# A change to a kernel

A Trainium2 kernel in Tile. Each change is traced through the code before it is run; then its result is given, and at the end why.

## The inputs

The reference program's inputs, by name, type and shape:

~~~text
L0_attn_x: float32 [16, 256, 128]
L0_attn_Wq: float32 [128, 128]
L0_attn_Wk: float32 [128, 128]
L0_attn_Wv: float32 [128, 128]
L0_attn_Wo: float32 [128, 128]
L0_ffn_Wr: float32 [8, 128]
L0_ffn_A: float32 [8, 64, 128]
L0_ffn_Bw: float32 [8, 128, 64]
L1_attn_Wq: float32 [128, 128]
L1_attn_Wk: float32 [128, 128]
L1_attn_Wv: float32 [128, 256]
L1_attn_Wg: float32 [128, 256]
L1_attn_Wo: float32 [256, 128]
L1_attn_gn_weight: float32 [64]
L1_ffn_Wqkv: float32 [6, 128, 3072]
L1_ffn_q_scale: float32 [6, 64]
L1_ffn_k_scale: float32 [6, 64]
L1_ffn_Wo: float32 [6, 1024, 128]
L1_ffn_ln_g: float32 [6, 128]
L1_ffn_ln_b: float32 [6, 128]
L1_ffn_W1: float32 [6, 128, 682]
L1_ffn_b1: float32 [6, 682]
L1_ffn_W2: float32 [6, 341, 128]
L1_ffn_b2: float32 [6, 128]
~~~

## The kernel

This version passes the check below. Parts that the changes do not touch are left out, as marked.

~~~python
import math
from contextlib import ExitStack
from functools import partial
import numpy as np
import concourse.bass as bass
import concourse.tile as tile
from concourse import mybir
from concourse._compat import with_exitstack
F32 = mybir.dt.float32
AF = mybir.ActivationFunctionType
ALU = mybir.AluOpType
AX = mybir.AxisListType
P = 128
NSEQ, T, D = 16, 256, 128
NPAIR = NSEQ // 2
# ... lines 16 to 20 left out
DEPTH, H2, D2, WIN = 6, 16, 64, 32
INNER = H2 * D2
FF = int(D * 4 * 2 / 3)
FFC = [(0, 128), (128, 128), (256, FF - 256)]
XW = WIN + T + 1
NVEC = 9
NRING = 8
def _tables():
# ... lines 29 to 33 left out
    qi = i[:, None] % WIN
    col = np.arange(2 * WIN)[None, :]
    band = (col >= qi) & (col <= qi + WIN)
    first = band & ((i[:, None] >= WIN) | (col >= WIN))
    band = np.where(np.stack([first, band], 1), 0.0, NEG)
# ... lines 39 to 50 left out
    for g in gam:
        for kt in range(2):
            rel = np.arange(kt * P, T)[None, :] - (kt * P + i)[:, None]
            rows.append(np.where(rel >= 0, g ** np.maximum(rel, 0), 0.0))
# ... lines 55 to 58 left out
    sc = base[:, None] ** ((t - T // 2) / (WIN // 2))[None, :]
# ... lines 60 to 62 left out
    tabs = np.stack([cos, sin]).transpose(3, 0, 1, 2, 4).reshape(WIN, -1)
    c["rot2"] = np.tile(tabs, (4, 1))
    e = np.arange(WIN)
    head, blk = e // 8, e % 8
    b8 = np.arange(8)
    gather = (i[:, None, None] // WIN == head[None, None, :]) & (blk[None, None, :] == b8[None, :, None])
# ... lines 69 to 72 left out
    before = (e[None, :] < e[:, None]).astype(np.float64).reshape(1, -1)
    c["before"] = np.broadcast_to(before, (P, NE * NE))
    return {k: np.ascontiguousarray(v, dtype=np.float32) for k, v in c.items()}
_EARLY = ["mask0", "rcos", "rsin", "decay", "expand", "before"]
_LATE = ["ident", "band", "gather"]
@with_exitstack
def kernel_body(ctx: ExitStack, tc: tile.TileContext, a: dict, widths: dict, out: bass.AP):
# ... lines 80 to 82 left out
    const = ctx.enter_context(tc.tile_pool(name="const", bufs=1))
    xres = ctx.enter_context(tc.tile_pool(name="xres", bufs=1))
    psum = dict(space=bass.MemoryType.PSUM)
    dram = ctx.enter_context(tc.tile_pool(name="dram", bufs=1, space=bass.MemoryType.DRAM))
    def bank(pool, name):
        return pool.tile([P, 512], F32, tag=pool.name, name=name)
    def load_consts(pool, names, array):
        whole = pool.tile([P, sum(widths[n] for n in names)], F32, name=f"c_{names[0]}")
        nc.scalar.dma_start(out=whole, in_=array)
        got, at = {}, 0
        for n in names:
            got[n] = whole[:, at : at + widths[n]]
            at += widths[n]
        return got
    c = load_consts(const, _LATE, a["late"])
# ... lines 98 to 101 left out
        ps = bank(ps_tr, f"tr_{name}")
# ... lines 103 to 105 left out
    def norm_stats(wk, src, name):
# ... lines 107 to 116 left out
        nc.gpsimd.tensor_tensor(nb, mv[:, :, 0], rs, ALU.mult)
        nc.gpsimd.tensor_scalar(nb, nb, -1.0, None, ALU.mult)
        return rs, nb
    def norm_apply(wk, src, rs, nb, name):
        kind = name[0] if name[0] == "a" else int(name[1:]) % 2
        z = wk.tile([P, 4, D], F32, tag=f"ln_z{kind}", bufs=1, name=f"z_{name}")
        for k in range(4):
            nc.scalar.activation(z[:, k, :], src[:, k, :], AF.Identity, bias=nb[:, k : k + 1], scale=rs[:, k : k + 1])
        return z
    class Pair:
        def __init__(self, g):
            self.g, self.pe, self.on = g, {}, None
        def prepare(self, w, wk):
# ... lines 130 to 141 stand in the diff
                nat = wk.tile([P, 512], F32, tag=f"a_{name}", bufs=1, name=f"nat_{name}{g}")
                nc.scalar.mul(nat, ps, scale)
                to = headed[name][g % 2]
                nc.sync.dma_start(out=to, in_=nat)
# ... lines 146 to 152 stand in the diff
            for k in range(4):
                nc.tensor.matmul(
                    ps[:, k * P : (k + 1) * P], lhsT=zT[:, k * P : (k + 1) * P], rhs=w["wv"], start=True, stop=True
                )
            self.vals = w["vals"]
            nc.scalar.copy(
                self.vals.rearrange("t k h d -> t (k h) d")[:, :, 0:D0], ps.rearrange("t (n d) -> t n d", d=D0)
            )
        def scores(self, s, ch):
            g, qT, kT = self.g, self.qT, self.kT
            self.ps = ps_s.tile([P, 4, 512], F32, tag="s", name=f"sa{g}_{s}{ch}")
            for tt in range(2):
                q0 = s * T + tt * P
                for r in range(4):
                    rows = slice(32 * r, 32 * r + 32)
                    nc.tensor.matmul(
                        self.ps[:, r, P : 3 * P] if tt else self.ps[:, r, 0:P],
                        lhsT=qT[rows, ch, q0 : q0 + P],
                        rhs=kT[rows, ch, s * T : s * T + (tt + 1) * P],
                        start=True,
                        stop=True,
                    )
        def maxima(self, w, wk, s, ch, r):
            for tt in range(2):
                cols = slice(P, 3 * P) if tt else slice(0, P)
                junk = wk.tile([P, 2 * P], F32, tag="a_junk", name=f"junk{self.g}_{s}{ch}{r}{tt}")
                nc.vector.tensor_tensor_reduce(
                    out=junk[:, 0 : (tt + 1) * P],
                    in0=self.ps[:, r, cols],
                    in1=w["mask0"][:, cols],
                    scale=-1.0,
                    scalar=-NEG,
                    op0=ALU.add,
                    op1=ALU.min,
                    accum_out=w["less"][s][:, tt, ch, r, D0 : D0 + 1],
                )
        def turn(self, w, s, ch):
            self.mt = bank(ps_tr, f"mt{self.g}_{s}{ch}")
            for tt in range(2):
# ... lines 192 to 228 left out
        def outputs(self, wk, s, ch):
# ... lines 230 to 233 left out
            pe = [self.pe.pop((s, ch, half)) for half in range(2)]
            for kt in range(2):
                for r in range(4):
                    e = pe[r // 2][:, :, r % 2, :]
                    nc.tensor.matmul(
                        ps[32 * r : 32 * r + 32, kt * P : T],
                        lhsT=self.vals[:, 2 * s + kt, 4 * ch + r, :],
                        rhs=e[:, 2, :] if kt else e[:, 0:2, :],
                        start=(kt == 0),
                        stop=(kt == 1),
                    )
            nc.scalar.copy(self.oT[:, ch, :], ps[:, 0:T])
        def divide(self, wk, s):
            g, oT = self.g, self.oT
            if s == 0:
                self.on = wk.tile([P, 4, D], F32, tag="a_on", bufs=1, name=f"on{g}")
            on = self.on
            for tt in range(2):
                ps = bank(ps_tr, f"ta{g}_{s}{tt}")
                for ch in range(4):
                    nc.tensor.transpose(ps[:, ch * P : (ch + 1) * P], oT[:, ch, tt * P : (tt + 1) * P], ident)
                def over(ps=ps, tt=tt):
                    p3 = ps.rearrange("t (h d) -> t h d", d=32)
                    rec = wk.tile([P, H0, 1], F32, tag="a_rec", name=f"rec{g}_{s}{tt}")
                    nc.vector.reciprocal(rec, p3[:, :, D0 : D0 + 1])
                    nc.vector.tensor_tensor(
                        on[:, 2 * s + tt, :].rearrange("t (h d) -> t h d", h=H0),
                        p3[:, :, 0:D0],
                        rec.to_broadcast([P, H0, D0]),
                        ALU.mult,
                    )
                yield over
        def project(self, w, wk):
# ... lines 267 to 279 stand in the diff
    def mixture(g, w, wk):
# ... lines 281 to 293 stand in the diff
        nc.tensor.matmul(pl[0:2, 0:NE], lhsT=zT[:, 0:512:T], rhs=w["wr"], start=True, stop=True)
        gate = small(NE, "gate")
        lg = small(NE, "lg")
        nc.scalar.copy(lg, pl[0:2, 0:NE])
        def choose():
            mine = lg[:, :, None].to_broadcast([2, NE, NE])
            other = lg[:, None, :].to_broadcast([2, NE, NE])
            gt, eq = small(NE * NE, "gt"), small(NE * NE, "eq")
            gt3 = gt.rearrange("p (e f) -> p e f", e=NE)
            eq3 = eq.rearrange("p (e f) -> p e f", e=NE)
            nc.vector.tensor_tensor(gt3, other, mine, ALU.is_gt)
            nc.vector.tensor_tensor(eq3, other, mine, ALU.is_equal)
            nc.vector.tensor_tensor(eq, eq, w["before"][0:2, :], ALU.mult)
            nc.vector.tensor_tensor(gt, gt, eq, ALU.add)
            rank, chosen = small(NE, "rank"), small(NE, "chosen")
            nc.vector.tensor_reduce(rank, gt3, AX.X, ALU.add)
            nc.vector.tensor_scalar(chosen, rank, TOPK - 0.5, None, ALU.is_lt)
            mx, ex, sm = small(1, "mx"), small(NE, "ex"), small(1, "sm")
            nc.vector.tensor_reduce(mx, lg, AX.X, ALU.max, negate=True)
            nc.scalar.activation(ex, lg, AF.Exp, bias=mx)
            nc.vector.tensor_tensor(ex, ex, chosen, ALU.mult)
# ... lines 315 to 327 stand in the diff
                pe[:, 2 * ch : 2 * ch + 2],
                lhsT=w["expand"][0:NE, ch * P : (ch + 1) * P],
                rhs=gT,
                start=True,
                stop=True,
            )
        gcol = wk.tile([P, 4, 2], F32, tag="m_gcol", name=f"gcol{g}")
        nc.scalar.copy(gcol.rearrange("p c s -> p (c s)"), pe[:, 0:8])
# ... lines 336 to 343 stand in the diff
                nc.tensor.matmul(
                    pm[:, s * P : (s + 1) * P],
                    lhsT=wag[:, s, ch, :],
                    rhs=w["wb"][:, ch, :],
                    start=(ch == 0),
                    stop=(ch == 3),
# ... lines 350 to 372 stand in the diff
            for tt in range(2):
                at = s * T + tt * P
                nc.tensor.matmul(
                    ps[:, tt * T : (tt + 1) * T], lhsT=zT[:, at : at + P], rhs=w["wqk"], start=True, stop=True
                )
            t1 = wk.tile([P, 512], F32, tag="r_t1", name=f"t1r{g}_{s}")
            t1s.append(t1)
            def rotate(ps=ps, t1=t1, s=s):
                t2 = wk.tile([P, 512], F32, tag="r_t2", bufs=1, name=f"t2r{g}_{s}")
                nc.vector.tensor_tensor(t1, ps, w["rcos"], ALU.mult)
                half = "p (n s d) -> p n s d"
                nc.vector.tensor_tensor(
                    t2.rearrange(half, s=2, d=DK1 // 2),
                    ps.rearrange(half, s=2, d=DK1 // 2)[:, :, ::-1, :],
                    w["rsin"].rearrange(half, s=2, d=DK1 // 2),
                    ALU.mult,
                )
                nc.gpsimd.tensor_tensor(t1, t1, t2, ALU.add)
            yield rotate
        v = wk.tile([P, 4, 2 * D], F32, tag="r_v", bufs=1, name=f"vr{g}")
        gs = wk.tile([P, 4, 2 * D], F32, tag="r_g", bufs=1, name=f"gr{g}")
        def gated(k):
            ps = bank(ps_tr, f"pvg{g}_{k}")
            nc.tensor.matmul(ps, lhsT=zT[:, k * P : (k + 1) * P], rhs=w["wvg"], start=True, stop=True)
            nc.scalar.activation(gs[:, k, :], ps[:, 2 * D : 4 * D], AF.Tanh, scale=0.5)
            nc.scalar.copy(v[:, k, :], ps[:, 0 : 2 * D])
            return partial(
                nc.vector.scalar_tensor_tensor, gs[:, k, :], gs[:, k, :], 1.0, ps[:, 2 * D : 4 * D], ALU.add, ALU.mult
            )
        qks = []
        for k in range(4):
            yield gated(k)
            if k % 2:
                s = k // 2
                qk = wk.tile([P, 2, 2, P], F32, tag="r_qk", name=f"qk{g}_{s}")
# ... lines 408 to 414 stand in the diff
            for kt in range(2):
                for n in range(2):
                    rows = slice(DK1 * (2 * h2 + n), DK1 * (2 * h2 + n + 1))
                    nc.tensor.matmul(
                        pss[n][:, T : T + P] if kt else pss[n][:, 0:T],
                        lhsT=qks[s][rows, kt, 1, :],
                        rhs=qks[s][rows, 1, 0, :] if kt else qks[s][rows, :, 0, :],
                        start=True,
                        stop=True,
                    )
            def decayed():
                for n in range(2):
                    h = 2 * h2 + n
                    at = wk.tile([P, T + P], F32, tag="r_at", bufs=6, name=f"at{g}_{s}_{h}")
                    nc.vector.tensor_tensor(
                        at, pss[n][:, 0 : T + P], w["decay"][:, h * (T + P) : (h + 1) * (T + P)], ALU.mult
# ... lines 431 to 434 left out
        def weighed(s, tt):
# ... lines 436 to 447 left out
            if tt == 0:
                os_.append(
                    (
                        wk.tile([P, 2, T], F32, tag="r_o", name=f"ro{g}_{s}"),
                        wk.tile([P, 2, T], F32, tag="r_sq", bufs=1, name=f"sq{g}_{s}"),
                    )
                )
            ob, sq = os_[s]
            nc.scalar.activation(sq[:, tt, :], o[:, 0:T], AF.Square)
            nc.scalar.copy(ob[:, tt, :], o[:, 0:T])
            nc.gpsimd.tensor_tensor(ob[:, tt, :], ob[:, tt, :], gs[:, 2 * s + tt, :], ALU.mult)
        def normed(s):
            ob, sq = os_[s]
            ms = wk.tile([P, 8], F32, tag="r_ms", name=f"ms{g}_{s}")
            nc.vector.tensor_reduce(ms, sq.rearrange("p t (n d) -> p (t n) d", d=DV1), AX.X, ALU.add)
            nc.vector.tensor_scalar(ms, ms, 1.0 / DV1, EPS, ALU.mult, ALU.add)
            nc.gpsimd.tensor_tensor(ms, ms, mhalf[:, 0:8], ALU.pow)
            on = wk.tile([P, 4, P], F32, tag="r_on", name=f"onr{g}_{s}")
            nc.gpsimd.tensor_tensor(
                on.rearrange("p a (n d) -> p (a n) d", d=DV1),
                ob.rearrange("p t (n d) -> p (t n) d", d=DV1),
                ms[:, :, None].to_broadcast([P, 8, DV1]),
                ALU.mult,
            )
            ons.append(on)
        oT = wk.tile([P, 2, 512], F32, tag="r_oT", bufs=1, name=f"oTr{g}")
        yield raw(0, 0)
# ... lines 475 to 497 stand in the diff
                nc.tensor.matmul(
                    y[:, k * P : (k + 1) * P],
                    lhsT=oT[:, ch, k * P : (k + 1) * P],
                    rhs=w["wo1"][:, ch, :],
# ... lines 502 to 522 stand in the diff
        nc.gpsimd.memset(xt[:, :, 0 : WIN + 1], 0.0)
        xs.append(xt)
    def xs_halves(g, s):
        return (xs[g][0:64, s, WIN : WIN + T], xs[g][64:128, s, WIN + 1 : WIN + 1 + T])
    scaled = [dram.tile([P, 2, 2, 2, T], F32, name=f"rot{l}") for l in range(DEPTH)]
    def scale_tables(pool):
        qks = pool.tile([P, DEPTH, 2, 2], F32, tag="qks", bufs=1, name="qks")
        nc.scalar.dma_start(out=qks, in_=a["qks"].rearrange("p (l k h) -> p l k h", l=DEPTH, k=2))
        for l in range(DEPTH):
            for k in range(2):
                mine = pool.tile([P, 2, 2, T], F32, tag="rot", bufs=1, name=f"rot_l{l}_{k}")
# ... lines 534 to 536 left out
                for cs in range(2):
                    yield
                    sc = qks[:, l, k, ::-1] if cs else qks[:, l, k, :]
                    nc.gpsimd.tensor_tensor(
                        mine[:, cs], mine[:, cs], sc[:, :, None].to_broadcast([P, 2, T]), ALU.mult
                    )
                nc.sync.dma_start(out=scaled[l][:, :, k], in_=mine)
    kept = [dram.tile([P, 4, D], F32, name=f"kept{g}") for g in range(NPAIR)]
    xn = []
    with ExitStack() as early:
        xp = early.enter_context(tc.tile_pool(name="xp", bufs=1))
        ew = early.enter_context(tc.tile_pool(name="ew", bufs=1))
        for g in range(NPAIR):
            xt = xp.tile([P, 4, D], F32, name=f"xn{g}")
            nc.sync.dma_start(out=xt, in_=x_tok[g])
            xn.append(xt)
        w = load_consts(ew, _EARLY, a["early"])
        for name, shape, src in (
# ... lines 555 to 559 left out
            ("wa", [P, 4, D], a["wa"].rearrange("(c p) h -> p c h", p=P)),
            ("wb", [P, 4, D], a["wb"].rearrange("(c p) h -> p c h", p=P)),
            ("wqk", [P, 2 * P], a["wqk1"]),
            ("wvg", [P, 4 * P], a["wvg1"]),
            ("wo1", [P, 2, D], a["wo1"].rearrange("(c p) n -> p c n", p=P)),
# ... lines 565 to 574 left out
        for n in range(2):
            for kind in ("qT", "kT"):
# ... lines 577 to 583 left out
                w[kind].append(t)
        w["vals"] = ew.tile([P, 4, H0, 32], F32, name="vals")
        nc.gpsimd.memset(w["vals"][:, :, :, D0:], 0.0)
        nc.gpsimd.memset(w["vals"][:, :, :, D0 : D0 + 1], 1.0)
        w["less"] = []
        for n in range(2):
            t = ew.tile([P, 2, 4, 4, 32], F32, name=f"less{n}")
            nc.gpsimd.memset(t, 0.0)
            w["less"].append(t)
        nc.scalar.mul(w["gn"], w["gn"], 0.5)
        ps_s = early.enter_context(tc.tile_pool(name="ps_sa", bufs=1, **psum))
        ps_p = early.enter_context(tc.tile_pool(name="ps_pa", bufs=1, **psum))
        ps_tr = early.enter_context(tc.tile_pool(name="ps_ma", bufs=2, **psum))
# ... lines 597 to 635 stand in the diff
                pairs[0].maxima(w, wk, 0, 0, r)
            for n, (g, s, ch) in enumerate(steps):
                here = pairs[g]
                ahead = steps[n + 1] if n + 1 < len(steps) else None
                behind = steps[n - 1] if n else None
# ... lines 641 to 664 stand in the diff
                between()
                maxima(1)
                flush()
                if behind:
# ... lines 669 to 710 stand in the diff
    ps_tr = ps_m
    vecs = kc.tile([P, DEPTH, NVEC], F32, name="vecs")
    nc.scalar.dma_start(out=vecs, in_=a["vecs"].rearrange("p (l n) -> p l n", l=DEPTH))
    ring = []
    for n in range(NRING):
        t = kc.tile([P, 2, 2, WIN + T], F32, name=f"qk{n}")
        nc.gpsimd.memset(t[:, :, :, 0:WIN], 0.0)
        ring.append(t)
    band = c["band"]
    gather = c["gather"].rearrange("p (b m) -> p b m", b=8)
    vdr = [dram.tile([WIN + T, INNER], F32, name=f"vdr{n}") for n in range(2)]
    ndr = [dram.tile([2, H2, T], F32, name=f"ndr{n}") for n in range(2)]
    for n in range(2):
        nc.gpsimd.memset(ring[n][0:WIN, :, :, :], 0.0)
        nc.sync.dma_start(
            out=vdr[n][0:WIN, :].rearrange("t (k h n) -> t k h n", k=2, h=2), in_=ring[n][0:WIN, :, :, WIN:]
        )
    def load_qk(l, G):
        w = lw.tile([P, 2, 2, P], F32, tag=f"wqk{G}", name=f"wqk{l}_{G}")
        src = a["wqk2"][l].rearrange("d (g k h n) -> d g k h n", g=4, k=2, h=2)
        nc.sync.dma_start(out=w, in_=src[:, G])
        return w
    def load_rot(l):
        rot = lw.tile([P, 2, 2, 2, T], F32, tag="rot", name=f"rot{l}")
        nc.sync.dma_start(out=rot, in_=scaled[l])
        return rot
# ... lines 737 to 740 left out
    def load_o(l):
        w = kc.tile([P, 8, D], F32, tag="wo", name=f"wo{l}")
        nc.sync.dma_start(out=w, in_=a["wo2"][l].rearrange("p (c n) -> p c n", c=8))
        return w
    def load_ff(l):
        w1 = kc.tile([P, 2 * FF], F32, tag="w1", name=f"w1_{l}")
        w2 = kc.tile([P, 3, D], F32, tag="w2", name=f"w2_{l}")
        nc.sync.dma_start(out=w1, in_=a["w1"][l])
        nc.sync.dma_start(out=w2[:, 0:2, :], in_=a["w2"][l, 0:256].rearrange("(c p) n -> p c n", p=P))
        nc.sync.dma_start(out=w2[0 : FF - 256, 2, :], in_=a["w2"][l, 256:FF])
        return w1, w2
    class Unit:
        def __init__(self, u):
            self.u, self.l, self.q = u, u // NSEQ, u % NSEQ
            self.g, self.s = self.q // 2, self.q % 2
            self.qk = [ring[(4 * u + G) % NRING] for G in range(4)]
            self.sqs, self.t2, self.sms, self.pTs = [], [], [], {}
# ... lines 758 to 777 stand in the diff
        def norms(self):
            u = self.u
            nr = bank(ps_m, f"nr{u}")[:, 0:64]
            for b in range(8):
                for hf in range(2):
                    for G in range(4):
                        nc.tensor.matmul(
                            nr[32 * G : 32 * G + 32, :],
                            lhsT=gather[:, b, :],
                            rhs=self.sqs[G][:, :, hf, WIN * b : WIN * b + WIN],
                            start=(b == 0 and hf == 0),
                            stop=(b == 7 and hf == 1),
                        )
            rn = s2.tile([P, 64], F32, tag="rn", name=f"rn{u}")
# ... lines 792 to 795 left out
            nc.sync.dma_start(
                out=nd.rearrange("k h (b t) -> (h b) k t", t=WIN), in_=rn.rearrange("p (k t) -> p k t", k=2)
            )
            self.bc = s2.tile([P, 4, 2, T], F32, tag="bc", bufs=1, name=f"bc{u}")
# ... lines 800 to 805 left out
        def normalise(self, G):
            to = self.qk[G][:, :, :, WIN : WIN + T]
            nc.gpsimd.tensor_tensor(to, to, self.bc[:, G, :, None, :].to_broadcast([P, 2, 2, T]), ALU.mult)
        def values(self, tt):
            u, w = self.u, weights["v"]
            vn = s2.tile([P, 2, 512], F32, tag="vn", name=f"vn{u}_{tt}")
            cols = slice(WIN + tt * P, WIN + (tt + 1) * P)
# ... lines 813 to 817 left out
            nc.sync.dma_start(
                out=vd[WIN + tt * P : WIN + (tt + 1) * P, :], in_=vn.rearrange("t p n -> t (p n)")
            )
            if tt == 1:
                self.v = s2.tile([P, 8, 8, D2], F32, tag="v", name=f"v{u}")
                for p in range(2):
                    src = vd[0:64, p * 512 : (p + 1) * 512]
                    src = bass.AP(src.tensor, src.offset, [[INNER, 64], [WIN * INNER, 8], [1, 512]])
                    nc.sync.dma_start(out=self.v[64 * p : 64 * p + 64].rearrange("c b j d -> c b (j d)"), in_=src)
        def scores(self, hu, tt):
            u, qk = self.u, self.qk
            if tt == 0:
                self.ps = ps_s.tile([P, 2, 2, 2, 2, 2 * WIN], F32, tag="s", name=f"s{u}_{hu}")
            for G in range(4):
                for hf in range(2):
                    for b in range(4):
                        for r2 in range(2):
                            rows = slice(32 * (2 * hu + r2), 32 * (2 * hu + r2) + 32)
                            at = WIN * (4 * tt + b)
                            nc.tensor.matmul(
                                self.ps[32 * b : 32 * b + 32, r2, tt, G // 2, G % 2, :],
                                lhsT=qk[G][rows, 0, hf, WIN + at : 2 * WIN + at],
                                rhs=qk[G][rows, 1, hf, at : at + 2 * WIN],
                                start=(hf == 0),
                                stop=(hf == 1),
                            )
        def shifted(self, hu):
            u = self.u
            sm = s2.tile([P, 2, 2, 2, 2, 2 * WIN], F32, tag="sm", name=f"sm{u}_{hu}")
# ... lines 847 to 853 left out
            mx = s2.tile([P, 16], F32, tag="mx", name=f"mx{u}_{hu}")
            nc.vector.tensor_reduce(mx, s3, AX.X, ALU.max)
            nc.gpsimd.tensor_tensor(s3, s3, mx[:, :, None].to_broadcast([P, 16, 2 * WIN]), ALU.subtract)
            self.sms.append(sm)
# ... lines 858 to 860 left out
        def sums(self, hu):
            if hu == 0:
                self.rec = s2.tile([P, 4, 2, 2, 2], F32, tag="rec", name=f"rec{self.u}")
            su = s2.tile([P, 16], F32, tag="su", name=f"su{self.u}_{hu}")
# ... lines 865 to 870 left out
        def turn(self, hu, tt):
# ... lines 872 to 874 left out
            pT = s2.tile([P, 512], F32, tag="pT", bufs=3, name=f"pT{self.u}_{hu}{tt}")
            nc.scalar.copy(pT, pt)
            self.pTs[hu, tt] = pT
        def outputs(self, hu, tt):
            if hu == 0:
                self.o = ps_o.tile([P, 2, 8, D2], F32, tag="o", name=f"o{self.u}_{tt}")
            pT = self.pTs.pop((hu, tt))
            for j in range(4):
                for b in range(4):
                    for p in range(2):
                        rows = slice(64 * p, 64 * p + 64)
                        at = j * P + WIN * b
                        nc.tensor.matmul(
                            self.o[WIN * b : WIN * b + WIN, p, 4 * hu + j, :],
                            lhsT=pT[rows, at : at + WIN],
# ... lines 890 to 893 left out
        def finish(self, tt):
            self.on = s2.tile([P, 2, 4, P], F32, tag="on", bufs=1, name=f"on{self.u}_{tt}")
            nc.vector.tensor_tensor(
                self.on.rearrange("t p m (e d) -> t (p m e) d", e=2),
# ... lines 898 to 901 left out
                ALU.mult,
            )
        def turn_back(self, tt):
            if tt == 0:
                self.oT = s2.tile([P, 8, T], F32, tag="oT", bufs=1, name=f"oT{self.u}")
            for p in range(2):
                ot = bank(ps_m, f"ot{self.u}_{tt}{p}")
                for m in range(4):
                    nc.tensor.transpose(ot[:, m * P : (m + 1) * P], self.on[:, p, m, :], ident)
# ... lines 911 to 913 left out
        def project_out(self):
            y = bank(ps_m, f"y{self.u}")
            for ch in range(8):
                nc.tensor.matmul(
                    y[:, 0:T], lhsT=weights["o"][:, ch, :], rhs=self.oT[:, ch, :], start=(ch == 0), stop=(ch == 7)
                )
            for hf, dst in enumerate(xs_halves(self.g, self.s)):
                nc.vector.tensor_tensor(dst, dst, y[64 * hf : 64 * hf + 64, 0:T], ALU.add)
    def feed_forward(l, g):
# ... lines 923 to 925 left out
        def first():
            ps = bank(ps_m, f"fn{l}_{g}")
            for k in range(4):
                cols = slice(WIN + (k % 2) * P, WIN + (k % 2 + 1) * P)
                nc.tensor.transpose(ps[:, k * P : (k + 1) * P], xs[g][:, k // 2, cols], ident)
            nat = s2.tile([P, 4, D], F32, tag="f_nat", bufs=1, name=f"nat{l}_{g}")
            nc.scalar.copy(nat.rearrange("p k d -> p (k d)"), ps)
            st = s2.tile([P, 4, 6], F32, tag="ln_st", name=f"st_f{l}_{g}")
            mv = s2.tile([P, 4, 2], F32, tag="ln_mv", name=f"mv_f{l}_{g}")
# ... lines 935 to 937 left out
            rs = s2.tile([P, 4], F32, tag="rs", name=f"rs_f{l}_{g}")
# ... lines 939 to 941 left out
            if last:
                t["res"] = s2.tile([P, 4, D], F32, tag="f_res", bufs=1, name=f"res{g}")
                nc.sync.dma_start(out=t["res"], in_=kept[g])
        def centred():
            nat, mv, rs = t["nat"], t["mv"], t["rs"]
            z = t["z"] = s2.tile([P, 4, D], F32, tag="ln_z", name=f"z_f{l}_{g}")
            for k in range(4):
                nc.vector.tensor_scalar(
                    z[:, k, :], nat[:, k, :], mv[:, k, 0:1], rs[:, k : k + 1], ALU.subtract, ALU.mult
                )
        def second():
            t["zT"] = s2.tile([P, 512], F32, tag="f_zT", bufs=1, name=f"fz{l}_{g}")
# ... lines 954 to 956 left out
            t["h"] = s2.tile([P, 3, 512], F32, tag="f_h", bufs=1, name=f"fh{l}_{g}")
        def gated(n):
            f0, m = FFC[n]
            w1, zT = weights["ff"][0], t["zT"]
            pg = bank(ps_m, f"fg{l}_{g}{n}")
            nc.tensor.matmul(pg[0:m, :], lhsT=w1[:, FF + f0 : FF + f0 + m], rhs=zT, start=True, stop=True)
            gl = s2.tile([P, 512], F32, tag="f_gl", bufs=1, name=f"fgl{l}_{g}{n}")
# ... lines 964 to 966 left out
            nc.vector.scalar_tensor_tensor(
                t["h"][0:m, n, :], pa[0:m, :], vec[0:m, n : n + 1], gl[0:m, :], ALU.add, ALU.mult
            )
        def final():
            y = bank(ps_m, f"fy{l}_{g}")
            for n, (_, m) in enumerate(FFC):
                nc.tensor.matmul(
                    y, lhsT=weights["ff"][1][0:m, n, :], rhs=t["h"][0:m, n, :], start=(n == 0), stop=(n == 2)
                )
            end = s2.tile([P, 2, T], F32, tag="f_nat", bufs=1, name=f"end{g}") if last else None
            for hf in range(2):
                rows = slice(64 * hf, 64 * hf + 64)
                old = xs[g][rows, :, WIN + hf : WIN + hf + T]
# ... lines 980 to 996 left out
        return [first, centred, second, partial(gated, 0), gated_rest, final]
    weights = {}
    units = [Unit(u) for u in range(DEPTH * NSEQ)]
    later = []
    def step(i, of, *args):
        if 0 <= i < len(units):
            getattr(units[i], of)(*args)
    def filler():
        if later:
            later.pop(0)()
    def load(i, what, how, first=0):
        if 0 <= i < len(units) and units[i].q == first:
            weights[what] = how(units[i].l)
    def projected(i, G):
        step(i, "project", G)
        load(i + 1, ("qk", G), partial(load_qk, G=G))
    with tc.manual_schedule():
        for G in range(4):
            load(0, ("qk", G), partial(load_qk, G=G))
        load(0, "rot", load_rot)
        load(0, "v", load_v)
        for i in range(-2, len(units) + 1):
            load(i - 1, "o", load_o)
# ... lines 1020 to 1025 stand in the diff
            load(i + 2, "v", load_v)
# ... lines 1027 to 1035 stand in the diff
            step(i, "turn", 0, 0)
# ... lines 1037 to 1053 stand in the diff
            step(i, "outputs", 1, 0)
            step(i, "finish", 0)
# ... lines 1056 to 1062 stand in the diff
            step(i + 2, "norms")
            step(i + 2, "add", 3)
            filler()
# ... lines 1066 to 1072 stand in the diff
    import concourse.bacc as _bacc
    from concourse.bass_utils import run_bass_kernel_spmd as _run
    f = {k: np.asarray(v) for k, v in inputs.items()}
    consts = _tables()
    widths = {k: v.shape[1] for k, v in consts.items()}
    vecs = np.zeros((P, DEPTH, NVEC), np.float32)
    b1 = f["L1_ffn_b1"]
    for n, (f0, m) in enumerate(FFC):
        vecs[:m, :, n] = b1[:, f0 : f0 + m].T
        vecs[:m, :, 3 + n] = b1[:, FF + f0 : FF + f0 + m].T
    for n, name in ((6, "ln_g"), (7, "ln_b"), (8, "b2")):
        vecs[:, :, n] = f[f"L1_ffn_{name}"].T
    qkv = f["L1_ffn_Wqkv"]
    wqk2 = qkv[:, :, : 2 * INNER].reshape(DEPTH, D, 2, 4, 4, 2, WIN).transpose(0, 1, 3, 2, 5, 4, 6)
    wqk2 = wqk2.reshape(DEPTH, D, 2 * INNER)
    wv2 = qkv[:, :, 2 * INNER :].reshape(DEPTH, D, 2, 2, 4, D2).transpose(0, 1, 3, 4, 2, 5)
    wv2 = wv2.reshape(DEPTH, D, INNER)
    wo2 = f["L1_ffn_Wo"].reshape(DEPTH, 2, 2, 4, D2, D).transpose(0, 1, 4, 2, 3, 5)
    wo2 = wo2.reshape(DEPTH, P, 8 * D)
    qks = np.stack([f["L1_ffn_q_scale"], f["L1_ffn_k_scale"]]).reshape(2, DEPTH, 2, WIN)
    qks = np.tile(qks.transpose(3, 1, 0, 2).reshape(WIN, -1), (4, 1))
    arrays = {
        "x": f["L0_attn_x"],
        "late": np.concatenate([consts[n] for n in _LATE], 1),
# ... lines 1097 to 1102 left out
        "wa": f["L0_ffn_A"].reshape(NE * RANK, D),
        "wb": f["L0_ffn_Bw"].transpose(0, 2, 1).reshape(NE * RANK, D),
# ... lines 1105 to 1120 left out
    for name, v in arrays.items():
        v = np.ascontiguousarray(v)
        sent[f"in_{name}_dram"] = v
        args[name] = nc.dram_tensor(f"in_{name}_dram", v.shape, mybir.dt.from_np(v.dtype), kind="ExternalInput").ap()
    out = nc.dram_tensor("out_0_dram", (NSEQ, T, D), F32, kind="ExternalOutput").ap()
# ... lines 1126 to 1129 left out
~~~

## The check

Each version is built for the chip and then run in the instruction-level simulator with its race detector on. The run must end, and the outputs must be finite and agree with the reference within bounds. A version can fail by a data race, a semaphore race, a deadlock, NaN or inf, wrong values, a read of memory that it has not written, or a refusal by the build. The simulator fills memory that was never written with NaN and refuses most reads of bytes that still belong to an earlier tile. Tile gives a tile its slot at its first write; tiles of one tag take their slots in the order in which the code first writes them, while other ready work may be reordered; a deadlock over slots is found when the kernel is built.

## Change 1, to the kernel above

~~~diff
--- before.py
+++ after.py
@@ -130,12 +130,12 @@
             g, t = self.g, {}
             def stats():
                 t["rs"], t["nb"] = norm_stats(wk, xn[g], f"a{g}")
-            yield stats
+            yield stats, 4
             t["z"] = norm_apply(wk, xn[g], t["rs"], t["nb"], f"a{g}")
-            yield None
+            yield 2
             zT = self.zT = wk.tile([P, 512], F32, tag="a_zT", bufs=1, name=f"zTa{g}")
             nc.scalar.copy(zT, transposed(t["z"], f"a{g}"))
-            yield None
+            yield 1
             for name, dst, scale in (("wq", w["qT"][g % 2], 1.0 / math.sqrt(D0)), ("wk", w["kT"][g % 2], 1.0)):
                 ps = bank(ps_tr, f"pa{name}{g}")
                 nc.tensor.matmul(ps, lhsT=w[name], rhs=zT, start=True, stop=True)
@@ -146,7 +146,7 @@
                 for r in range(4):
                     src = to.rearrange("(c r d) t -> r d c t", r=4, d=D0)[r]
                     nc.sync.dma_start(out=dst[32 * r : 32 * r + D0], in_=src)
-                yield None
+                yield 1
             self.qT, self.kT = w["qT"][g % 2], w["kT"][g % 2]
         def values(self, w):
             ps, zT = bank(ps_tr, f"pav{self.g}"), self.zT
@@ -267,13 +267,13 @@
             g = self.g
             onT = wk.tile([P, 512], F32, tag="a_onT", bufs=1, name=f"onTa{g}")
             nc.scalar.copy(onT, transposed(self.on, f"oa{g}"))
-            yield None
+            yield 1
             y = bank(ps_tr, f"ya{g}")
             for k in range(4):
                 nc.tensor.matmul(
                     y[:, k * P : (k + 1) * P], lhsT=onT[:, k * P : (k + 1) * P], rhs=w["wo"], start=True, stop=True
                 )
-            yield partial(add_to, g, y)
+            yield partial(add_to, g, y), 2
     def add_to(g, y):
         xf = xn[g].rearrange("p k d -> p (k d)")
         nc.vector.tensor_tensor(xf, xf, y, ALU.add)
@@ -281,13 +281,13 @@
         t = {}
         def stats():
             t["rs"], t["nb"] = norm_stats(wk, xn[g], f"m{g}")
-        yield stats
+        yield stats, 4
         z = norm_apply(wk, xn[g], t["rs"], t["nb"], f"m{g}")
-        yield None
+        yield 2
         zT = wk.tile([P, 512], F32, tag="m_zT", bufs=1, name=f"zTm{g}")
         nc.scalar.copy(zT, transposed(z, f"m{g}"))
         nc.gpsimd.tensor_tensor(xn[g], xn[g], z, ALU.add)
-        yield None
+        yield 1
         def small(n, tag):
             return wk.tile([2, n], F32, tag=f"m_{tag}", name=f"{tag}{g}")
         pl = bank(ps_tr, f"pl{g}")
@@ -315,13 +315,12 @@
             nc.vector.tensor_reduce(sm, ex, AX.X, ALU.add)
             nc.vector.reciprocal(sm, sm)
             nc.vector.tensor_scalar(gate, ex, sm, None, ALU.mult)
-        yield choose
-        yield None
+        yield choose, 5
         pg = bank(ps_tr, f"pg{g}")
         nc.tensor.matmul(pg[0:NE, 0:2], lhsT=gate, rhs=ident[0:2, 0:2], start=True, stop=True)
         gT = wk.tile([NE, 2], F32, tag="m_gT", name=f"gT{g}")
         nc.scalar.copy(gT, pg[0:NE, 0:2])
-        yield None
+        yield 1
         pe = bank(ps_tr, f"pe{g}")
         for ch in range(4):
             nc.tensor.matmul(
@@ -336,8 +335,7 @@
         wag = wk.tile([P, 2, 4, D], F32, tag="m_wag", bufs=1, name=f"wag{g}")
         for s in range(2):
             nc.gpsimd.tensor_tensor(wag[:, s], w["wa"], gcol[:, :, s : s + 1].to_broadcast([P, 4, D]), ALU.mult)
-        yield None
-        yield None
+        yield 3
         pm = bank(ps_tr, f"pm{g}")
         for s in range(2):
             for ch in range(4):
@@ -350,23 +348,23 @@
                 )
         mix = wk.tile([P, 2, P], F32, tag="m_mix", name=f"mix{g}")
         nc.scalar.copy(mix.rearrange("p s n -> p (s n)"), pm[:, 0 : 2 * P])
-        yield None
+        yield 1
         y = bank(ps_tr, f"ym{g}")
         for k in range(4):
             nc.tensor.matmul(
                 y[:, k * P : (k + 1) * P], lhsT=zT[:, k * P : (k + 1) * P], rhs=mix[:, k // 2, :], start=True, stop=True
             )
-        yield partial(add_to, g, y)
+        yield partial(add_to, g, y), 2
     def retention(g, w, wk):
         t = {}
         def stats():
             t["rs"], t["nb"] = norm_stats(wk, xn[g], f"r{g}")
-        yield stats
+        yield stats, 4
         z = norm_apply(wk, xn[g], t["rs"], t["nb"], f"r{g}")
-        yield None
+        yield 2
         zT = wk.tile([P, 512], F32, tag="r_zT", bufs=1, name=f"zTr{g}")
         nc.scalar.copy(zT, transposed(z, f"r{g}"))
-        yield None
+        yield 1
         t1s = []
         for s in range(2):
             ps = bank(ps_tr, f"pqk{g}_{s}")
@@ -408,7 +406,7 @@
                 tr = transposed(t1s[s].rearrange("p (k d) -> p k d", k=4), f"qk{g}_{s}")
                 nc.scalar.copy(qk.rearrange("p t k n -> p (t k n)"), tr)
                 qks.append(qk)
-                yield None
+                yield 1
         attn = {}
         def raw(s, h2):
             pss = [bank(ps_tr, f"sr{g}_{s}_{h}") for h in (2 * h2, 2 * h2 + 1)]
@@ -475,23 +473,22 @@
         yield raw(0, 1)
         yield raw(1, 0)
         weighed(0, 0)
-        yield None
+        yield 1
         weighed(0, 1)
         yield partial(normed, 0)
         yield raw(1, 1)
         weighed(1, 0)
-        yield None
+        yield 1
         weighed(1, 1)
-        yield partial(normed, 1)
+        yield partial(normed, 1), 2
         for s in range(2):
-            yield None
             tr = transposed(ons[s], f"onr{g}_{s}")
             nc.scalar.mul(
                 oT[:, :, s * T : (s + 1) * T].rearrange("p c (t n) -> p t c n", t=2),
                 tr.rearrange("p (t c n) -> p t c n", t=2, c=2),
                 w["gn"],
             )
-        yield None
+            yield 2
         y = bank(ps_tr, f"yr{g}")
         for k in range(4):
             for ch in range(2):
@@ -502,21 +499,21 @@
                     start=(ch == 0),
                     stop=(ch == 1),
                 )
-        yield partial(add_to, g, y)
+        yield partial(add_to, g, y), 2
     def enter_stack(g, wk):
         nc.sync.dma_start(out=kept[g], in_=xn[g])
         t = {}
         def stats():
             t["rs"], t["nb"] = norm_stats(wk, xn[g], f"s{g}")
-        yield stats
+        yield stats, 4
         z = norm_apply(wk, xn[g], t["rs"], t["nb"], f"s{g}")
-        yield None
+        yield 2
         ps = transposed(z, f"s{g}")
         for s in range(2):
             lo, hi = xs_halves(g, s)
             nc.scalar.copy(lo, ps[0:64, s * T : (s + 1) * T])
             nc.scalar.copy(hi, ps[64:128, s * T : (s + 1) * T])
-        yield None
+        yield 1
     xs = []
     for g in range(NPAIR):
         xt = xres.tile([P, 2, XW], F32, name=f"xs{g}")
@@ -597,39 +594,44 @@
         wk = early.enter_context(tc.tile_pool(name="wk", bufs=2))
         pairs = [Pair(g) for g in range(NPAIR)]
         steps = [(g, s, ch) for g in range(NPAIR) for s in range(2) for ch in range(4)]
-        late = []
-        before, after = [], []
-        live = []
-        def item(queue):
-            while queue:
-                try:
-                    got = next(queue[0])
-                except StopIteration:
-                    queue.pop(0)
-                    continue
-                if got is not None:
-                    late.append(got)
-                return True
-            return False
+        late, live = [], []
+        class Chain:
+            def __init__(self, *parts):
+                self.parts, self.ready = list(parts), 0
+            def item(self, ahead=None):
+                while self.parts and not (ahead and len(ahead.parts) >= len(self.parts)):
+                    try:
+                        got = next(self.parts[0])
+                    except StopIteration:
+                        self.parts.pop(0)
+                        continue
+                    post, gap = got if isinstance(got, tuple) else (None, got) if isinstance(got, int) else (got, 1)
+                    if post:
+                        late.append(post)
+                    self.ready = place[0] + gap
+                    return True
+                return False
+        place = [0]
         def flush():
             while late:
                 late.pop(0)()
         def chain(g):
-            yield from pairs[g].project(w, wk)
-            yield from mixture(g, w, wk)
-            yield from retention(g, w, wk)
-            yield from enter_stack(g, wk)
-        def between():
-            for _ in range(len(live)):
-                q = live.pop(0)
-                if item(q):
-                    live.append(q)
+            return Chain(pairs[g].project(w, wk), mixture(g, w, wk), retention(g, w, wk), enter_stack(g, wk))
+        def between(first=()):
+            place[0] += 1
+            live[:] = [c for c in live if c.parts]
+            for c in first:
+                if c.ready <= place[0] and c.item():
+                    return
+            for n, c in enumerate(live):
+                if c.ready <= place[0] and c.item(live[n - 1] if n else None):
                     return
         tables = scale_tables(wk)
         with tc.manual_schedule():
             next(tables)
-            before.append(pairs[0].prepare(w, wk))
-            while item(before):
+            before = Chain(pairs[0].prepare(w, wk))
+            after = Chain()
+            while before.item():
                 flush()
             pairs[0].scores(0, 0)
             for r in range(4):
@@ -641,24 +643,18 @@
                 def maxima(r):
                     if ahead:
                         pairs[ahead[0]].maxima(w, wk, ahead[1], ahead[2], r)
-                if (s, ch) == (0, 0):
-                    while item(before):
+                if (s, ch) == (0, 0) and g + 1 < NPAIR:
+                    before = Chain(pairs[g + 1].prepare(w, wk))
+                if (s, ch) == (0, 2) and g > 0:
+                    live.append(chain(g - 1))
+                if (s, ch) == (1, 3):
+                    while before.item():
                         flush()
-                    if g + 1 < NPAIR:
-                        before.append(pairs[g + 1].prepare(w, wk))
-                if (s, ch) == (0, 2) and len(live) > 1:
-                    while item(live[0]):
-                        flush()
-                    live.pop(0)
-                if (s, ch) == (0, 2) and g > 0:
-                    live.append([chain(g - 1)])
                 here.turn(w, s, ch)
-                item(before)
-                flush()
                 here.shift(wk, s, ch)
                 if ahead:
                     pairs[ahead[0]].scores(ahead[1], ahead[2])
-                between()
+                between([before])
                 maxima(0)
                 here.probabilities(wk, s, ch, 0)
                 flush()
@@ -669,42 +665,35 @@
                     pairs[behind[0]].outputs(wk, behind[1], behind[2])
                 if (s, ch) == (0, 0):
                     here.values(w)
-                if behind:
-                    if behind[2] == 3:
-                        after.append(pairs[behind[0]].divide(wk, behind[1]))
+                if behind and behind[2] == 3:
+                    after = Chain(pairs[behind[0]].divide(wk, behind[1]))
                 flush()
                 maxima(2)
-                if not item(before):
-                    between()
+                between([before])
                 here.probabilities(wk, s, ch, 1)
                 flush()
                 maxima(3)
                 between()
                 flush()
                 next(tables, None)
-                if after:
-                    item(after)
-                else:
-                    between()
+                between([after])
                 flush()
                 between()
                 flush()
             pairs[NPAIR - 1].outputs(wk, 1, 3)
-            after.append(pairs[NPAIR - 1].divide(wk, 1))
-            while item(after):
+            after = Chain(pairs[NPAIR - 1].divide(wk, 1))
+            while after.item():
                 flush()
             for _ in tables:
                 pass
-            live.append([chain(NPAIR - 1)])
+            live.append(chain(NPAIR - 1))
             while live:
-                for q in live[:1] + live:
-                    item(q)
-                    flush()
-                live = [q for q in live if q]
+                between()
+                flush()
     lw = ctx.enter_context(tc.tile_pool(name="lw", bufs=1))
     kc = ctx.enter_context(tc.tile_pool(name="kc", bufs=1))
     s2 = ctx.enter_context(tc.tile_pool(name="s2", bufs=2))
-    ps_qk = ctx.enter_context(tc.tile_pool(name="ps_qk", bufs=1, **psum))
+    ps_qk = ctx.enter_context(tc.tile_pool(name="ps_qk", bufs=2, **psum))
     ps_s = ctx.enter_context(tc.tile_pool(name="ps_sc", bufs=1, **psum))
     ps_o = ctx.enter_context(tc.tile_pool(name="ps_ob", bufs=1, **psum))
     ps_m = ctx.enter_context(tc.tile_pool(name="ps_m", bufs=2, **psum))
@@ -758,20 +747,17 @@
         def project(self, G):
             u, w, rot = self.u, weights["qk", G], weights["rot"]
             xq = xs[self.g][:, self.s, WIN : WIN + T]
-            ps = ps_qk.tile([P, 2, 2, T], F32, tag="qk", name=f"pqk{u}_{G}")
+            sq = s2.tile([P, 2, 2, T], F32, tag="sq", bufs=4, name=f"sq{u}_{G}")
+            t2 = s2.tile([P, 2, 2, T], F32, tag="t2", name=f"t2_{u}_{G}")
             for k in range(2):
+                ps = ps_qk.tile([P, 2, T], F32, tag="qk", name=f"pqk{u}_{G}{k}")
                 for hf in range(2):
-                    nc.tensor.matmul(ps[:, k, hf, :], lhsT=w[:, k, hf, :], rhs=xq, start=True, stop=True)
-            sq = s2.tile([P, 2, 2, T], F32, tag="sq", bufs=4, name=f"sq{u}_{G}")
-            nc.scalar.activation(sq, ps, AF.Square)
+                    nc.tensor.matmul(ps[:, hf, :], lhsT=w[:, k, hf, :], rhs=xq, start=True, stop=True)
+                nc.scalar.activation(sq[:, k], ps, AF.Square)
+                nc.vector.tensor_tensor(t2[:, k], ps[:, ::-1, :], rot[:, 1, k], ALU.mult)
+                nc.vector.tensor_tensor(self.qk[G][:, k, :, WIN : WIN + T], ps, rot[:, 0, k], ALU.mult)
             self.sqs.append(sq)
-            t2 = s2.tile([P, 2, 2, T], F32, tag="t2", name=f"t2_{u}_{G}")
-            nc.vector.tensor_tensor(t2, ps[:, :, ::-1, :], rot[:, 1], ALU.mult)
             self.t2.append(t2)
-            self.ps_qk = ps
-        def rotate(self, G):
-            to = self.qk[G][:, :, :, WIN : WIN + T]
-            nc.vector.tensor_tensor(to, self.ps_qk, weights["rot"][:, 0], ALU.mult)
         def add(self, G):
             to = self.qk[G][:, :, :, WIN : WIN + T]
             nc.gpsimd.tensor_tensor(to, to, self.t2[G], ALU.add)
@@ -1020,6 +1006,7 @@
             load(i, "ff", load_ff, first=3)
             step(i, "scores", 0, 0)
             step(i + 1, "values", 0)
+            step(i - 1, "turn_back", 1)
             step(i, "scores", 0, 1)
             step(i, "shifted", 0)
             step(i + 1, "values", 1)
@@ -1027,9 +1014,11 @@
             step(i, "scores", 1, 0)
             step(i, "exponentials", 0)
             step(i + 1, "normalise", 0)
+            step(i - 1, "project_out")
+            if i >= 1 and units[i - 1].s == 1:
+                later += feed_forward(units[i - 1].l, units[i - 1].g)
+            step(i, "scores", 1, 1)
             projected(i + 2, 0)
-            step(i, "scores", 1, 1)
-            step(i + 2, "rotate", 0)
             step(i + 2, "add", 0)
             step(i, "shifted", 1)
             step(i + 1, "normalise", 1)
@@ -1037,17 +1026,12 @@
             step(i, "turn", 0, 1)
             filler()
             projected(i + 2, 1)
-            step(i + 2, "rotate", 1)
             step(i, "exponentials", 1)
             step(i, "outputs", 0, 0)
-            step(i - 1, "project_out")
-            if i >= 1 and units[i - 1].s == 1:
-                later += feed_forward(units[i - 1].l, units[i - 1].g)
             step(i, "sums", 0)
             step(i + 2, "add", 1)
             step(i + 1, "normalise", 2)
             projected(i + 2, 2)
-            step(i + 2, "rotate", 2)
             step(i, "turn", 1, 0)
             step(i, "turn", 1, 1)
             step(i, "sums", 1)
@@ -1056,7 +1040,6 @@
             step(i + 2, "add", 2)
             step(i + 1, "normalise", 3)
             projected(i + 2, 3)
-            step(i + 2, "rotate", 3)
             load(i + 3, "rot", load_rot)
             step(i, "outputs", 0, 1)
             step(i, "turn_back", 0)
@@ -1066,7 +1049,6 @@
             step(i, "outputs", 1, 1)
             step(i, "finish", 1)
             filler()
-            step(i, "turn_back", 1)
         while later:
             filler()
 def kernel(**inputs):
~~~

### Trace

**1. The diff, hunk by hunk.**
- `prepare`, `project`, `mixture`, `retention`, `enter_stack`: yields become gaps, or (post, gap). No tile shape changes.
- Driver: `item(queue)` becomes class `Chain` with `ready` and a parts guard. `between(first)` advances `place[0]`, serves `first`, then `live` oldest first. The forced drain of `live[0]` at `(0, 2)` is removed. The drain of `before` moves from (0,0) to (1,3).
- Tail: `live` is drained by `between()`.
- `ps_qk`: bufs 1 to 2, tile [P,2,2,T] to [P,2,T]. `rotate` is folded into `project`.
- Stack loop: `turn_back(i-1, 1)`, `scores(i, 1, 1)`, `project_out` and the feed-forward append move.

**2. PSUM size of `ps_qk`.** The old tile is 2·2·256·4 = 4096 B, two banks. The new one is 2048 B, one bank, with two buffers. The total is unchanged, and each matmul writes 256 columns inside one bank.

**3. `project` in the stack.** For each k, two matmuls write `ps[:, hf, :]`; the Square, the `t2` product and the `qk` product then read it. All three reads are issued before the next use of that slot, two tiles later. `t2[:, k]`, `rot[:, 1, k]` and `ps[:, ::-1, :]` are all [P,2,T], and each VectorE product has one PSUM input. `add` and `norms` read after both k are written.

**4. Moved stack steps.** Does `on` (bufs 1) survive into the next trip? `finish(i-1, 1)` writes it, `turn_back(i-1, 1)` now reads it early in trip i, and `finish(i, 0)` writes the next one later. `oT` (bufs 1): `project_out(i-1)` reads it before `turn_back(i, 0)` starts the new tile. At i = 96, `step(95, ...)` still runs and `while later` drains. `load(i - 1, "o")` at the top of the trip precedes `project_out`. No fault here.

**5. `prepare` of the next pair.** Number the six `between` calls of a step b1 to b6, so place = 6j + i within a pair (48 per pair). `before` is served at b1 and b3, `after` at b5. `prepare` has gaps 4, 2, 1, 1, 1, so it runs at places 1, 7, 9, 13, 15. Its `a_zT` (bufs 1) is written at 9, after `here.values(w)` of step 0 read the old one. Before the pair changes, the generator has run to its end (at place 19, with `while before.item()` at (1,3) only a backstop), so `self.qT` is set before `scores` of the next pair.

**6. `divide`.** `after` is created at steps j = 0 and j = 4 and served at b5. It takes places 5, 11 (s = 1 of the previous pair) and 29, 35 (s = 0 of this pair). Place 29 first writes a new tile `tag="a_on", bufs=1` through `over`, flushed immediately.

**7. Question: is the old `a_on` read before place 29?** Its reader is `transposed(self.on, ...)` in `project`, the first item of `chain(g - 1)`, appended at step j = 2 (place 13). Formerly `while item(live[0])` emptied the older chain there, and the sole live chain then got the following openings. That drain is gone. Now an older chain goes first, and the new one runs only at a place where the older is not ready.

Chain 0 in pair 1: project 14, 16; mixture 18, 22, 24, 25, 30, 31, 34, 36; retention 38, 42, 44, 45, 46, 47, 48. In pair 2: 2, 3, 4, 6 (gated and qk), 8, 10, 12 (raw), 14, 16, 17, 18, 19. `partial(normed, 1), 2` leaves 20 open.

Chain 1 reads `on` at place 20 of pair 2, before 29. This trip is in order.

**8. Next trip.** Chain 1 shares places with chain 0: 22 (y), mixture 24, 28, 30, 32, 37, 38, 41, 42, retention 44, 48. In pair 3: zT 2, rotate 3, 4, then 6, 8, 10, 12, 14, 16 (gated and qk), raw 17, 18, 19, weighed and normed 20, 21, raw 22, then 23, 24. The next opening is 25, where chain 2 reads `on`. Still before 29, with less room: the retention start slips later (38, then 44), and a chain's gaps sum to about 59, above 48, so neighbouring chains overlap.

**9. The trip after that.** Chain 2 in pair 3: y 27, mixture 31, 37, 39, 40 (choose, gap 5), 45, 46 (gap 3). In pair 4: mix 2, ym 3 (gap 2), 5 belongs to `after`, retention stats 6, z 10, zT 12, rotate 14, 16 (13 and 15 belong to `before`), gated and qk 17 to 22, raw 23, 24, 25, weighed 26, normed 27, raw 28.

Chain 3 is appended at place 13. Places 14 and 16 to 28 all go to chain 2, whose gaps there are all 1, and 13 and 15 to `before`. Chain 3 gets no item. At place 29 `between([after])` serves `divide` of pair 4, s = 0, and `flush()` issues `over`, the first write of on4 in the single `a_on` slot. Chain 2 then takes 30 and 31, and chain 3's `transposed(self.on, "oa3")` comes first at 32.

**10. Does anything release on3 sooner?** The slot frees only after on3's last reader, the transposes at place 32, which the code issues after on4's first write. The driver runs inside `tc.manual_schedule()`, which points to code order being kept. Then on4's write waits for a release standing behind it: a cycle over slots. Could reordering rescue it? Those transposes need a `ps_tr` bank, two in all, of which one is held by `ta4_0` until `over` runs; the other could still carry work to place 32 if the scheduler may pass the blocked write. The printed lines do not show that freedom.

**11. Remaining tags.** The guard `len(ahead.parts) >= len(self.parts)` keeps two chains out of the same part, covering `m_zT`, `r_zT`, `r_v`, `r_g` and the rest of the part-local single buffers. `ln_z` alternates by parity of g. The guard does not cover `a_on`, whose next writer is `divide`, outside the chains.

**12. Weighing.** Steps 2 to 5 close. The count in step 9 puts the first write of on4 ahead of the last read of on3 with one slot. The fault met first should be a slot deadlock found at the build. The remaining doubt is whether the scheduler may lift project(3) past the blocked write.

Verdict before the run: it deadlocks (chance of passing: 19 in 100).

### Result

The version deadlocked.

~~~text
DeadlockException: Deadlock detected!
Tile on4_3735 (needed by I-3743, InstTensorTensor from kernel.py::259) is waiting for a slot of tag 'a_on' of pool 'wk' (bufs=1); all of that tag's slots are held by on3_2914.
Tile or2_11_3772 (needed by I-3773, InstMatmult from kernel.py::439) is waiting for a slot of tag 'ps_ma' of pool 'ps_ma' (bufs=2); all of that tag's slots are held by mt4_11_3758, ta4_00_3736.
If the tiles on a line above must be live at the same time, raise bufs= for their tag or give some of them another tag.
  line 1108, in kernel: with tile.TileContext(nc) as tc:
~~~

## Trying a fix

Step 9 found it: `on4_3735` waits on `a_on`'s single slot, held by `on3_2914`, whose transposes stand behind chain 2's blocked `or2_11_3772`. Chain 3 must read `on3` before place 29. Running its first item at append, place 12, supplies that without another buffer.

~~~diff
--- before.py
+++ after.py
@@ -648,4 +648,5 @@
                 if (s, ch) == (0, 2) and g > 0:
                     live.append(chain(g - 1))
+                    live[-1].item()
                 if (s, ch) == (1, 3):
                     while before.item():
~~~

`divide` finishes each old `on` at place 11, so the transposes at 12 precede the next write at 29. The forced item skips the part guard and writes `a_onT`; recounting pairs 2 to 7 puts the older chain in retention each time, its `onT` read. No SBUF or PSUM is added. A fault in the later stack section, hidden so far, remains the main risk. Chance of passing: 84 in 100.

The patched version passed the check.

The pass confirms that no later fault was hidden on this input; the patched version was not run on a chip. The patch cures the fault: every appended chain reads its `on` before the next first write, however far chains drift. It gives up oldest-first service and the part guard for one item of each chain appended in the loop. `a_onT` then rests on the older chain having left `project`, counted for eight pairs only.

## Why change 1 failed

A slot is taken at a tile's first write and freed after the last use of the tile before it, here a read; the first half is in the check's text, and the second agrees with the message, where `on3_2914` still holds the slot. Before the change a chain had 38 items without gaps and a pair gave `live` 40 openings. Each chain had ended before the next was appended in the loop, so the new one read `on` at its first opening.

On a chip. The build stops while the instructions are being ordered, so no program exists and nothing reaches a chip.

The trace in hindsight. The verdict was right, by the real cause, and step 9 decided it. Its count holds, and so does step 8's gap sum of 59 (3 + 19 + 30 + 7).

Step 7 is false in "Formerly `while item(live[0])` emptied the older chain there": that loop ran only at `len(live) > 1`, and by count it never ran. The 38 items against 40 openings did the protecting.

Step 10 left open whether the other bank could "carry work to place 32". The result settles it: ordering went past the blocked write only as far as chain 2's item at place 31, because both banks were held. Why the `mt` bank was held rests on left-out lines; likely its reader stood behind the blocked multiply.

To carry over. When a change alters when queued items are served, check for each tag read in a queue and written outside it whether the last read of the tile that must give up its slot still comes before the first write that needs that slot, over enough rounds for any drift to show.
